# A change to a kernel

A Trainium2 kernel in raw Bass. Each change is traced through the code before it is run; then its result is given, and at the end why.

## The inputs

From the reference program:

~~~python
kernel_name = 'mk_dlrm_tower_d1_rec_r8_5dce54'
~~~

The reference program's inputs, by name, type and shape:

~~~text
dense_ctx: float32 [2048, 16]
ids: int32 [2048, 32]
tbl_0: float32 [1250, 256]
tbl_1: float32 [1000, 256]
tbl_2: float32 [1000, 256]
tbl_3: float32 [1000, 256]
tbl_4: float32 [12500, 256]
tbl_5: float32 [1250, 256]
tbl_6: float32 [1250, 256]
tbl_7: float32 [1000, 256]
tbl_8: float32 [12500, 256]
tbl_9: float32 [1000, 256]
tbl_10: float32 [1250, 256]
tbl_11: float32 [1000, 256]
tbl_12: float32 [12500, 256]
tbl_13: float32 [1000, 256]
tbl_14: float32 [1000, 256]
tbl_15: float32 [1000, 256]
tbl_16: float32 [12500, 256]
tbl_17: float32 [12500, 256]
tbl_18: float32 [1250, 256]
tbl_19: float32 [1000, 256]
tbl_20: float32 [1000, 256]
tbl_21: float32 [1000, 256]
tbl_22: float32 [12500, 256]
tbl_23: float32 [1250, 256]
tbl_24: float32 [1250, 256]
tbl_25: float32 [1000, 256]
tbl_26: float32 [1000, 256]
tbl_27: float32 [12500, 256]
tbl_28: float32 [1000, 256]
tbl_29: float32 [12500, 256]
tbl_30: float32 [1000, 256]
tbl_31: float32 [1000, 256]
W_top1: float32 [512, 512]
b_top1: float32 [512]
W_top2: float32 [512, 256]
b_top2: float32 [256]
W_top3: float32 [256, 1]
~~~

## The kernel

This version passes the check below. Lines that stand in the diff are not repeated here, as marked.

~~~python
import concourse.bass as bass
from concourse import mybir
# ... lines 3 to 8 stand in the diff
B = 2048
N = 32
D = 256
C = 16
H1 = 512
# ... lines 14 to 40 stand in the diff
            return stack.enter_context(nc.sbuf_tensor(name, shape, dt))
        def ps(name):
# ... lines 43 to 335 stand in the diff
        "b2": np.ascontiguousarray(np.asarray(b_top2).reshape(K2, P).T),
        "w3": np.ascontiguousarray(np.asarray(W_top3).reshape(K2, P).T),
    }
    nc = bacc.Bacc("TRN2", target_bir_lowering=False, num_devices=1)
    args = [nc.dram_tensor(n, a.shape, mybir.dt.from_np(a.dtype), kind="ExternalInput").ap()
            for n, a in arrays.items()]
    y = nc.dram_tensor("y", (1, B), F32, kind="ExternalOutput").ap()
    dlrm_tower(nc, *args, y)
    result = run_bass_kernel_spmd(nc, [arrays], core_ids=[0])
    return result.results[0]["y"].reshape(B, 1)
~~~

## The check

Each version is built for the chip and then run in the instruction-level simulator with its race detector on. The run must end, and the outputs must be finite and agree with the reference within bounds. A version can fail by a data race, a semaphore race, a deadlock, NaN or inf, wrong values, a read of memory that it has not written, or a refusal by the build. The simulator fills memory that was never written with NaN and refuses most reads of bytes that still belong to an earlier tile. The race detector takes semaphore waits and drains, with what follows from them, as order. Queue order serves between TensorE's matmuls and transposes, except in the row-tile case below; on another engine it does not order a compute instruction's write after an earlier compute instruction's read, whatever the distance. It also counts as data races, when nothing orders them, two engines on one PSUM bank and 32-partition quadrant, reads included; two matmuls from different row tiles of one tiling mode into one bank and quadrant; and two Pool instructions in which different Q7 cores both read or both write the same 16 partitions, the cores being counted from each operand's start partition. A wait on an engine's compute instruction covers its earlier compute instructions. Most reads of SBUF or PSUM bytes last written under another tensor's name are refused, padding included.

## Change 1, to the kernel above

~~~diff
--- before.py
+++ after.py
@@ -3,6 +3,8 @@
 from concourse.alu_op_type import AluOpType as ALU
 from contextlib import ExitStack
 F32 = mybir.dt.float32
+F32R = mybir.dt.float32r
+I32 = mybir.dt.int32
 U32 = mybir.dt.uint32
 ACT = mybir.ActivationFunctionType
 P = 128
@@ -14,27 +16,47 @@
 H2 = 256
 PAIRS = N * (N - 1) // 2
 FEAT = PAIRS + C
-SPT = P // N
-TPQ = 4
-TILES = B // SPT
-QUADS = TILES // TPQ
-GROUP = 512
-GROUPS = B // GROUP
-QPG = QUADS // GROUPS
-TPG = TILES // GROUPS
-RING = 8
-ROUNDS = QUADS // RING
-RPG = QPG // RING
-HALF = RPG // 2
+PAIR_AT = [r * (2 * N - r - 1) // 2 for r in range(N)]
 KD = D // P
 KF = FEAT // P
 K1 = H1 // P
 K2 = H2 // P
-PAIR_AT = [r * (2 * N - r - 1) // 2 for r in range(N)]
-T1_BANKS = N // TPQ
+NM = 2
+NG = N - NM
+VM = 1000
+KV = -(-VM // P)
+V_LAST = VM - (KV - 1) * P
+STEP = 64
+FPG = P // STEP
+TILES = NG // FPG
+STEPS = B // STEP
+BANKS = 4
+BANK = [4, 4, 4, TILES - 12]
+BLOCKS = STEP * N // P
+BPQ = 4
+SPB = P // N
+GROUP = 512
+GROUPS = B // GROUP
+SPG = GROUP // STEP
+BPG = GROUP // SPB
+UPG = SPG * BANKS
+PPG = 2 * NM
+HOTS = KV // 2
+WHOLE, EARLY, LATE = (0, BPG), (0, 96), (96, 32)
 A0 = {"t1": 0, "t2": 4, "l1": 6, "l2": 8, "l3": 9, "all": 10}
 A1 = {"t1": 0, "t2": 4, "l1": 6, "l2": 8, "all": 9}
-def dlrm_tower(nc, table, ids, base, ident, ctx_rows, w1, b1, w2, b2, w3, y):
+DENSE_PLAN = ([("t1", n, n) for n in range(8)] + [("t2", k, u) for k, u in enumerate((9, 10, 12, 13))]
+              + [("l1", m, u) for m, u in enumerate((15, 19, 21, 25))]
+              + [("l2", 0, 26), ("l2", 1, 27), ("l3", 0, 29)])
+DENSE_SOON = ([("t1", n, n) for n in range(8)] + [("t2", k, 8 + k) for k in range(4)]
+              + [("l1", m, u) for m, u in enumerate((12, 14, 16, 18))]
+              + [("l2", 0, 20), ("l2", 1, 21), ("l3", 0, 22)])
+EARLY_PLAN = ([("t1", n, 24 + n // 3) for n in range(8)] + [("t2", k, 27 + k // 2) for k in range(4)]
+              + [("l1", m, u) for m, u in enumerate((29, 29, 30, 30))]
+              + [("l2", 0, 31), ("l2", 1, 31), ("l3", 0, 31)])
+SELECT_PLAN = [("hot", p * HOTS + c, 6 * p + c) for p in range(PPG) for c in range(HOTS)] + \
+              [("sel", p, 6 * p + HOTS + 1) for p in range(PPG)]
+def dlrm_tower(nc, table, ids, base, ident, tab_m, ids_m, chunk_row, ctx_rows, w1, b1, w2, b2, w3, y):
     stack = ExitStack()
     with stack:
         def sb(name, shape, dt=F32):
@@ -43,293 +65,410 @@
             return stack.enter_context(nc.psum_tensor(name, [P, 512], F32))
         def sem(name):
             return stack.enter_context(nc.semaphore(name))
-        ids_sb = sb("ids_sb", [P, TILES], mybir.dt.int32)
-        base_sb = sb("base_sb", [P, 1])
+        ids_sb = sb("ids_sb", [P, STEPS * TILES], I32)
+        base_sb = sb("base_sb", [P, TILES])
         ident_sb = sb("ident_sb", [P, P])
-        ctx_sb = sb("ctx_sb", [P, GROUPS, SPT, C])
+        chunk_row_sb = sb("chunk_row_sb", [P, KV])
+        ids_m_sb = sb("ids_m_sb", [P, NM, B], I32)
+        ctx_sb = sb("ctx_sb", [P, GROUPS, SPB, C])
         w1_sb = sb("w1_sb", [P, KF, H1])
         b1_sb = sb("b1_sb", [P, K1])
         w2_sb = sb("w2_sb", [P, K1, H2])
         b2_sb = sb("b2_sb", [P, K2])
         w3_sb = sb("w3_sb", [P, K2])
-        row_at = sb("row_at", [P, RING * TPQ], U32)
-        rows = sb("rows", [P, RING, TPQ, D])
-        rows_t = sb("rows_t", [P, 2, KD, TPQ * P])
-        gram = sb("gram", [P, N, TPG])
-        feat = sb("feat", [P, SPT, FEAT])
+        row_at = sb("row_at", [P, 2, TILES], U32)
+        rows = sb("rows", [P, 2, TILES, D])
+        rows_t = sb("rows_t", [P, 2, KD, STEP * N])
+        tab_hi = sb("tab_hi", [P, NM, KV, D], F32R)
+        tab_lo = sb("tab_lo", [P, NM, KV, D], F32R)
+        hot = sb("hot", [P, HOTS, GROUP], F32R)
+        sel_t = sb("sel_t", [P, GROUPS, KD, NM, GROUP])
+        gram = sb("gram", [P, N, BPG])
+        tab_raw = gram[:, :, :].rearrange("p a b -> p (a b)").rearrange(
+            "p (f c d) -> p f c d", f=NM, c=KV)
+        feat = sb("feat", [P, SPB, FEAT])
+        h1 = feat
         feat_t = sb("feat_t", [P, KF, GROUP])
-        h1 = sb("h1", [P, K1, GROUP])
-        h2 = sb("h2", [P, K2, GROUP])
+        h2 = feat_t
         y_sb = sb("y_sb", [1, B])
-        turn_ps = [[ps(f"turn_ps{i}{k}") for k in range(KD)] for i in range(2)]
+        turn_ps = [ps(f"turn_ps{k}") for k in range(KD)]
         gram_ps = [ps(f"gram_ps{i}") for i in range(2)]
         dense_ps = [ps(f"dense_ps{i}") for i in range(2)]
-        ids_in = sem("ids_in")
-        ident_in = sem("ident_in")
-        consts_in = sem("consts_in")
+        sel_ps = [ps(f"sel_ps{k}") for k in range(KD)]
+        ids_in, ids_rest_in, ident_in = sem("ids_in"), sem("ids_rest_in"), sem("ident_in")
+        tab_in = [sem(f"tab_in{f}") for f in range(NM)]
+        ids_m_in, consts_in = sem("ids_m_in"), sem("consts_in")
         staged = sem("staged")
         slots_taken = sem("slots_taken")
-        landed = [sem(f"landed{s}") for s in range(RING)]
-        turned = sem("turned")
-        rows_t_dve = sem("rows_t_dve")
-        rows_t_act = sem("rows_t_act")
+        landed = [sem(f"landed{i}") for i in range(2 * BANKS)]
+        turned = [sem(f"turned{k}") for k in range(KD)]
+        kept = [sem(f"kept{k}") for k in range(KD)]
         gram_done = sem("gram_done")
         gram_kept = sem("gram_kept")
-        full0, full1 = sem("full0"), sem("full1")
-        done0, done1 = sem("done0"), sem("done1")
+        split_hi, split_lo = sem("split_hi"), sem("split_lo")
+        hot_done = sem("hot_done")
+        sel_done = sem("sel_done")
+        sel_kept = sem("sel_kept")
+        full = [sem(f"full{i}") for i in range(2)]
+        done = [sem(f"done{i}") for i in range(2)]
+        act_went_on = sem("act_went_on")
         stored = sem("stored")
+        first_of = [A0, A1]
+        def bank_view(c):
+            f0 = sum(BANK[:c]) * FPG
+            return slice(f0, f0 + BANK[c] * FPG)
         block = stack.enter_context(nc.Block())
         @block.sync
         def _(sp):
-            sp.dma_start(ids_sb[:, :], ids).then_inc(ids_in, 16)
+            early = 2 * TILES
+            sp.dma_start(ids_sb[:, 0:early], ids[:, 0:early]).then_inc(ids_in, 16)
             sp.dma_start(base_sb[:, :], base).then_inc(ids_in, 16)
             sp.dma_start(ident_sb[:, :], ident).then_inc(ident_in, 16)
+            for f in range(NM):
+                sp.dma_start(tab_raw[:, f, 0:KV - 1, :],
+                             tab_m[f, 0:(KV - 1) * P, :].rearrange("(c p) d -> p c d", p=P)
+                             ).then_inc(tab_in[f], 16)
+                sp.dma_start(tab_raw[0:V_LAST, f, KV - 1, :], tab_m[f, (KV - 1) * P:VM, :]
+                             ).then_inc(tab_in[f], 16)
+                if f == 0:
+                    sp.dma_start(chunk_row_sb[:, :], chunk_row).then_inc(ids_m_in, 16)
+                    sp.dma_start(ids_m_sb[:, :, 0:GROUP], ids_m[:, 0:GROUP].partition_broadcast(P)
+                                 ).then_inc(ids_m_in, 16)
+            sp.dma_start(ids_sb[:, early:], ids[:, early:]).then_inc(ids_rest_in, 16)
+            sp.dma_start(ids_m_sb[:, :, GROUP:], ids_m[:, GROUP:].partition_broadcast(P)
+                         ).then_inc(consts_in, 16)
             sp.dma_start(ctx_sb[:, :, :, :],
-                         ctx_rows.rearrange("(g t) (s c) -> t g s c", t=TPG, c=C)).then_inc(consts_in, 16)
+                         ctx_rows.rearrange("(g t) (s c) -> t g s c", t=BPG, c=C)).then_inc(consts_in, 16)
             sp.dma_start(w1_sb[:, :, :], w1.rearrange("(k p) n -> p k n", p=P)).then_inc(consts_in, 16)
             sp.dma_start(w2_sb[:, :, :], w2.rearrange("(k p) n -> p k n", p=P)).then_inc(consts_in, 16)
             sp.dma_start(b1_sb[:, :], b1).then_inc(consts_in, 16)
             sp.dma_start(b2_sb[:, :], b2).then_inc(consts_in, 16)
             sp.dma_start(w3_sb[:, :], w3).then_inc(consts_in, 16)
-            sp.wait_ge(done0, A0["all"] * GROUPS)
+            sp.wait_ge(done[0], A0["all"] * (GROUPS + 1))
             sp.dma_start(y, y_sb[:, :]).then_inc(stored, 16)
             sp.wait_ge(stored, 16)
         @block.gpsimd
         def _(pool):
-            with pool.Fori(0, ROUNDS) as r:
-                for s in range(RING):
-                    pool.wait_ge(staged, r * RING + (s + 1))
-                    pool.sem_inc(slots_taken, 1)
-                    for t in range(TPQ):
-                        at = s * TPQ + t
-                        nc.gpsimd.indirect_dma_start(
-                            out=rows[:, s, t, :], out_offset=None, in_=table,
-                            in_offset=bass.IndirectOffsetOnAxis(ap=row_at[:, at:at + 1], axis=0),
-                        ).then_inc(landed[s], 16)
+            with pool.Fori(0, STEPS // 2) as r:
+                for par in range(2):
+                    for c in range(BANKS):
+                        pool.wait_ge(staged, r * (2 * BANKS) + (par * BANKS + c + 1))
+                        pool.sem_inc(slots_taken, 1)
+                        for t in range(4 * c, 4 * c + BANK[c]):
+                            nc.gpsimd.indirect_dma_start(
+                                out=rows[:, par, t, :], out_offset=None, in_=table,
+                                in_offset=bass.IndirectOffsetOnAxis(ap=row_at[:, par, t:t + 1], axis=0),
+                            ).then_inc(landed[par * BANKS + c], 16)
         @block.tensor
         def _(pe):
-            def turn(s, rnd, q):
-                pe.wait_ge(landed[s], rnd * (16 * TPQ) + 16 * TPQ)
+            def turn(par, c, rnd, n):
+                pe.wait_ge(landed[par * BANKS + c], rnd * (16 * BANK[c]) + 16 * BANK[c])
+                for k in range(KD):
+                    if not isinstance(n, int) or n > 0:
+                        pe.wait_ge(kept[k], n)
+                    for t in range(BANK[c]):
+                        last = nc.tensor.transpose(turn_ps[k][:, t * P:(t + 1) * P],
+                                                   rows[:, par, 4 * c + t, k * P:(k + 1) * P],
+                                                   ident_sb[:, :])
+                    last.then_inc(turned[k], 1)
+            def multiply(par, c, q):
+                if c == 0:
+                    for k in range(KD):
+                        pe.wait_ge(kept[k], q + BANKS)
                 if not isinstance(q, int) or q >= 2:
-                    pe.wait_ge(rows_t_dve, q - 1)
-                    pe.wait_ge(rows_t_act, q - 1)
-                for k in range(KD):
-                    for t in range(TPQ):
-                        last = nc.tensor.transpose(turn_ps[s % 2][k][:, t * P:(t + 1) * P],
-                                                   rows[:, s, t, k * P:(k + 1) * P], ident_sb[:, :])
-                last.then_inc(turned, 1)
-            def gram_of(s, q, first=False):
-                pe.wait_ge(rows_t_dve, q + 1)
-                pe.wait_ge(rows_t_act, q + 1)
-                if not first:
                     pe.wait_ge(gram_kept, q - 1)
-                for t in range(TPQ):
+                for b in range(BPQ):
                     for k in range(KD):
-                        x = rows_t[:, s % 2, k, t * P:(t + 1) * P]
-                        last = nc.tensor.matmul(gram_ps[s % 2][:, t * P:(t + 1) * P], x, x,
+                        at = (c * BPQ + b) * P
+                        x = rows_t[:, par, k, at:at + P]
+                        last = nc.tensor.matmul(gram_ps[c % 2][:, b * P:(b + 1) * P], x, x,
                                                 start=(k == 0), stop=(k == KD - 1))
                 last.then_inc(gram_done, 1)
-            def pair(s, rnd, first=False):
-                q = rnd * RING + s
-                if s + 1 < RING:
-                    turn(s + 1, rnd, q + 1)
+            def select(piece, g):
+                f, half = divmod(piece, 2)
+                pe.wait_ge(hot_done, g * (PPG * HOTS) + (piece + 1) * HOTS)
+                if isinstance(g, int) and g == 0 and half == 0:
+                    pe.wait_ge(split_lo, 2 * f + 2)
+                if half == 0 and (f or not isinstance(g, int) or g):
+                    pe.wait_ge(sel_kept, g * NM + f)
+                for k in range(KD):
+                    for c in range(HOTS):
+                        v = half * HOTS + c
+                        rows_v = V_LAST if v == KV - 1 else P
+                        for tab in (tab_hi, tab_lo):
+                            last = nc.tensor.matmul(
+                                sel_ps[k][:, :], tab[0:rows_v, f, v, k * P:(k + 1) * P],
+                                hot[0:rows_v, c, :], start=(v == 0 and tab is tab_hi),
+                                stop=(v == KV - 1 and tab is tab_lo))
+                last.then_inc(sel_done, 1)
+            def dense(kind, n, d, part):
+                i = n % 2
+                end = part[0] + part[1]
+                cols = SPB * part[1]
+                if kind == "t1":
+                    if n == 0:
+                        pe.wait_ge(gram_kept, quads_of(d, part))
+                    if n > 1 or not isinstance(d, int) or d > 0:
+                        pe.wait_ge(done[i], d * first_of[i]["all"] + n // 2)
+                    for c in range(4):
+                        j = n * 4 + c
+                        if j < N - 1:
+                            last = nc.tensor.transpose(dense_ps[i][0:end, c * P:(c + 1) * P],
+                                                       gram[:, j, 0:end], ident_sb[:, :])
+                elif kind == "t2":
+                    for b in range(2):
+                        pe.wait_ge(done[b], d * first_of[b]["all"] + (first_of[b]["t2"] + n // 2))
+                    for c in range(SPB):
+                        last = nc.tensor.transpose(dense_ps[i][:, c * P:c * P + end],
+                                                   feat[0:end, c, n * P:(n + 1) * P],
+                                                   ident_sb[0:end, 0:end])
+                elif kind == "l1":
+                    for b in range(2):
+                        pe.wait_ge(done[b], d * first_of[b]["all"] + (first_of[b]["l1"] + n // 2))
+                    for k in range(KF):
+                        last = nc.tensor.matmul(dense_ps[i][:, 0:cols], w1_sb[:, k, n * P:(n + 1) * P],
+                                                feat_t[:, k, 0:cols], start=(k == 0), stop=(k == KF - 1))
+                elif kind == "l2":
+                    for b in range(2):
+                        pe.wait_ge(done[b], d * first_of[b]["all"] + first_of[b]["l2"])
+                    for k in range(K1):
+                        last = nc.tensor.matmul(dense_ps[i][:, 0:cols], w2_sb[:, k, n * P:(n + 1) * P],
+                                                h1[:, k, 0:cols], start=(k == 0), stop=(k == K1 - 1))
                 else:
-                    turn(0, rnd + 1, q + 1)
-                gram_of(s, q, first)
-            def rounds(g, start, end):
-                with pe.Fori(start, end) as i:
-                    for s in range(RING):
-                        pair(s, g * RPG + i)
-            def dense_front(g):
-                pe.wait_ge(gram_kept, g * QPG + QPG)
-                for n in range(T1_BANKS):
-                    if n % 2 == 0 and (n or not isinstance(g, int) or g):
-                        pe.wait_ge(done0, g * A0["all"] + (A0["t1"] + n // 2))
-                    if n % 2 == 1 and (n > 1 or not isinstance(g, int) or g):
-                        pe.wait_ge(done1, g * A1["all"] + (A1["t1"] + n // 2))
-                    for c in range(TPQ):
-                        j = n * TPQ + c
-                        if j < N - 1:
-                            last = nc.tensor.transpose(dense_ps[n % 2][:, c * P:(c + 1) * P],
-                                                       gram[:, j, :], ident_sb[:, :])
-                    last.then_inc((full0, full1)[n % 2], 1)
-                for k in range(KF):
-                    pe.wait_ge(done0, g * A0["all"] + (A0["t2"] + k // 2))
-                    pe.wait_ge(done1, g * A1["all"] + (A1["t2"] + k // 2))
-                    for c in range(SPT):
-                        last = nc.tensor.transpose(dense_ps[k % 2][:, c * P:(c + 1) * P],
-                                                   feat[:, c, k * P:(k + 1) * P], ident_sb[:, :])
-                    last.then_inc((full0, full1)[k % 2], 1)
-            def dense_back(g):
-                for m in range(K1):
-                    pe.wait_ge(done0, g * A0["all"] + (A0["l1"] + m // 2))
-                    pe.wait_ge(done1, g * A1["all"] + (A1["l1"] + m // 2))
-                    for k in range(KF):
-                        last = nc.tensor.matmul(dense_ps[m % 2][:, :], w1_sb[:, k, m * P:(m + 1) * P],
-                                                feat_t[:, k, :], start=(k == 0), stop=(k == KF - 1))
-                    last.then_inc((full0, full1)[m % 2], 1)
-                pe.wait_ge(done0, g * A0["all"] + A0["l2"])
-                pe.wait_ge(done1, g * A1["all"] + A1["l2"])
-                for m in range(K2):
-                    for k in range(K1):
-                        last = nc.tensor.matmul(dense_ps[m % 2][:, :], w2_sb[:, k, m * P:(m + 1) * P],
-                                                h1[:, k, :], start=(k == 0), stop=(k == K1 - 1))
-                    last.then_inc((full0, full1)[m % 2], 1)
-                pe.wait_ge(done0, g * A0["all"] + A0["l3"])
-                pe.wait_ge(done1, g * A1["all"] + A1["all"])
-                for k in range(K2):
-                    last = nc.tensor.matmul(dense_ps[0][0:1, :], w3_sb[:, k:k + 1], h2[:, k, :],
-                                            start=(k == 0), stop=(k == K2 - 1))
-                last.then_inc(full0, 1)
+                    pe.wait_ge(done[0], d * A0["all"] + A0["l3"])
+                    pe.wait_ge(done[1], d * A1["all"] + A1["all"])
+                    for k in range(K2):
+                        last = nc.tensor.matmul(dense_ps[0][0:1, 0:cols], w3_sb[:, k:k + 1],
+                                                h2[:, k, 0:cols], start=(k == 0), stop=(k == K2 - 1))
+                last.then_inc(full[i], 1)
+            def group(g, plan):
+                for u in range(UPG):
+                    i, c = divmod(u, BANKS)
+                    if not (isinstance(g, int) and g == GROUPS - 1 and i == SPG - 1):
+                        turn((i + 1) % 2, c, g * (SPG // 2) + (i + 1) // 2, g * UPG + (u + BANKS))
+                    multiply(i % 2, c, g * UPG + u)
+                    for kind, n, d, part in plan.get(u, ()):
+                        if kind == "sel":
+                            select(n, g + 1)
+                        elif kind != "hot":
+                            dense(kind, n, d, part)
             pe.wait_ge(ident_in, 16)
-            turn(0, 0, 0)
-            for s in range(RING):
-                pair(s, 0, first=(s < 2))
-            rounds(0, 1, RPG)
-            pe.wait_ge(consts_in, 16 * 6)
-            dense_front(0)
+            for p in range(PPG):
+                select(p, 0)
+            for c in range(BANKS):
+                turn(0, c, 0, c)
+            group(0, plan_of(0))
+            pe.wait_ge(consts_in, 16 * 7)
             with pe.Fori(1, GROUPS - 1) as g:
-                rounds(g, 0, HALF)
-                dense_back(g - 1)
-                rounds(g, HALF, RPG)
-                dense_front(g)
-            rounds(GROUPS - 1, 0, HALF)
-            dense_back(GROUPS - 2)
-            rounds(GROUPS - 1, HALF, RPG - 1)
-            for s in range(RING - 1):
-                pair(s, ROUNDS - 1)
-            gram_of(RING - 1, QUADS - 1)
-            dense_front(GROUPS - 1)
-            dense_back(GROUPS - 1)
+                group(g, plan_of(g))
+            group(GROUPS - 1, plan_of(GROUPS - 1))
+            for kind, n, _ in DENSE_PLAN:
+                dense(kind, n, GROUPS, LATE)
         @block.vector
         def _(dve):
-            def keep_turned(s, q):
-                dve.wait_ge(turned, q + 1)
-                nc.vector.tensor_copy(rows_t[:, s % 2, 1, :], turn_ps[s % 2][1][:, :]).then_inc(rows_t_dve, 1)
-            def stage(s, q):
-                nc.vector.tensor_scalar(row_at[:, s * TPQ:(s + 1) * TPQ], ids_sb[:, bass.ds(q * TPQ, TPQ)],
-                                        base_sb[:, 0:1], None, ALU.add).then_inc(staged, 1)
-            def keep_gram(s, q, tile):
+            def keep_turned(par, c, n):
+                dve.wait_ge(turned[1], n + 1)
+                nc.vector.tensor_copy(
+                    rows_t[:, par, 1, :].rearrange("p (s f) -> p f s", f=N)[:, bank_view(c), :],
+                    turn_ps[1][:, 0:BANK[c] * P].rearrange("p (f s) -> p f s", s=STEP)).then_inc(kept[1], 1)
+            def stage(par, c, step):
+                nc.vector.tensor_tensor(row_at[:, par, 4 * c:4 * c + BANK[c]],
+                                        ids_sb[:, bass.ds(step * TILES + 4 * c, BANK[c])],
+                                        base_sb[:, 4 * c:4 * c + BANK[c]], ALU.add).then_inc(staged, 1)
+            def keep_gram(c, q, first_block):
                 dve.wait_ge(gram_done, q + 1)
-                for c in range(SPT):
-                    block_ps = gram_ps[s % 2][c * N:(c + 1) * N, :].rearrange("p (t x) -> p t x", t=TPQ)
+                for s in range(SPB):
+                    own = gram_ps[c % 2][s * N:(s + 1) * N, :].rearrange("p (b x) -> p b x", b=BPQ)
                     last = nc.vector.tensor_copy(
-                        gram[c * N:(c + 1) * N, :, bass.ds(tile, TPQ)].rearrange("p j t -> p t j"),
-                        block_ps[:, :, c * N:(c + 1) * N])
+                        gram[s * N:(s + 1) * N, :, first_block:first_block + BPQ].rearrange("p j b -> p b j"),
+                        own[:, :, s * N:(s + 1) * N])
                 last.then_inc(gram_kept, 1)
-            def rounds(g, start, end):
-                with dve.Fori(start, end) as i:
-                    for s in range(RING):
-                        q = g * QPG + i * RING + s
-                        keep_turned(s + 1, q + 1)
-                        stage(s, q + RING)
-                        keep_gram(s, q, i * (RING * TPQ) + s * TPQ)
-            def dense_front(g):
-                for n in range(0, T1_BANKS, 2):
-                    dve.wait_ge(full0, g * A0["all"] + (A0["t1"] + n // 2 + 1))
+            def build_hot(chunk, number, g):
+                f, v = divmod(chunk, KV)
+                c = v % HOTS
+                if c == 0 and (not isinstance(number, int) or number > 0):
+                    dve.wait_ge(sel_done, number)
+                nc.vector.tensor_scalar(hot[:, c, :], ids_m_sb[:, f, bass.ds(g * GROUP, GROUP)],
+                                        chunk_row_sb[:, v:v + 1], None, ALU.is_equal).then_inc(hot_done, 1)
+            def dense(kind, n, d, part, g):
+                if n % 2:
+                    return
+                cols = SPB * part[1]
+                blocks = slice(part[0], part[0] + part[1])
+                dve.wait_ge(full[0], d * A0["all"] + (A0[kind] + n // 2 + 1))
+                if kind == "t1":
                     if n == 0:
-                        nc.vector.tensor_copy(feat[:, :, PAIRS:FEAT], ctx_sb[:, g, :, :])
-                    for c in range(TPQ):
-                        r = n * TPQ + c
-                        src = dense_ps[0][:, c * P:(c + 1) * P].rearrange("p (s i) -> p s i", s=SPT)
-                        last = nc.vector.tensor_copy(feat[:, :, PAIR_AT[r]:PAIR_AT[r] + N - 1 - r],
+                        nc.vector.tensor_copy(feat[blocks, :, PAIRS:FEAT], ctx_sb[blocks, g, :, :])
+                    for c in range(4):
+                        r = n * 4 + c
+                        src = dense_ps[0][blocks, c * P:(c + 1) * P].rearrange("p (s i) -> p s i", s=SPB)
+                        last = nc.vector.tensor_copy(feat[blocks, :, PAIR_AT[r]:PAIR_AT[r] + N - 1 - r],
                                                      src[:, :, r + 1:N])
-                    last.then_inc(done0, 1)
-                for k in range(0, KF, 2):
-                    dve.wait_ge(full0, g * A0["all"] + (A0["t2"] + k // 2 + 1))
-                    nc.vector.tensor_copy(feat_t[:, k, :], dense_ps[0][:, :]).then_inc(done0, 1)
-            def dense_back(g):
-                for m in range(0, K1, 2):
-                    dve.wait_ge(full0, g * A0["all"] + (A0["l1"] + m // 2 + 1))
-                    nc.vector.tensor_scalar(h1[:, m, :], dense_ps[0][:, :], b1_sb[:, m:m + 1], 0.0,
-                                            ALU.add, ALU.max).then_inc(done0, 1)
-                dve.wait_ge(full0, g * A0["all"] + (A0["l2"] + 1))
-                nc.vector.tensor_scalar(h2[:, 0, :], dense_ps[0][:, :], b2_sb[:, 0:1], 0.0,
-                                        ALU.add, ALU.max).then_inc(done0, 1)
-                dve.wait_ge(full0, g * A0["all"] + (A0["l3"] + 1))
-                nc.vector.tensor_copy(
-                    y_sb[0:1, bass.ds(g * GROUP, GROUP)].rearrange("p (t s) -> p s t", s=SPT),
-                    dense_ps[0][0:1, :].rearrange("p (s t) -> p s t", s=SPT)).then_inc(done0, 1)
+                elif kind == "t2":
+                    last = nc.vector.tensor_copy(
+                        feat_t[:, n, 0:cols].rearrange("p (s b) -> p s b", s=SPB),
+                        dense_ps[0][:, :].rearrange("p (s b) -> p s b", s=SPB)[:, :, blocks])
+                elif kind == "l1":
+                    last = nc.vector.tensor_scalar(h1[:, n, 0:cols], dense_ps[0][:, 0:cols],
+                                                   b1_sb[:, n:n + 1], 0.0, ALU.add, ALU.max)
+                elif kind == "l2":
+                    last = nc.vector.tensor_scalar(h2[:, n, 0:cols], dense_ps[0][:, 0:cols],
+                                                   b2_sb[:, n:n + 1], 0.0, ALU.add, ALU.max)
+                else:
+                    last = nc.vector.tensor_copy(
+                        y_sb[0:1, bass.ds(g * GROUP + part[0] * SPB, cols)].rearrange(
+                            "p (b s) -> p s b", s=SPB),
+                        dense_ps[0][0:1, 0:cols].rearrange("p (s b) -> p s b", s=SPB))
+                last.then_inc(done[0], 1)
+            def group(g, plan):
+                for u in range(UPG):
+                    i, c = divmod(u, BANKS)
+                    last_group = isinstance(g, int) and g == GROUPS - 1
+                    if not (last_group and i == SPG - 1):
+                        keep_turned((i + 1) % 2, c, g * UPG + (u + BANKS))
+                    if not (last_group and i + 3 >= SPG):
+                        stage((i + 1) % 2, c, g * SPG + (i + 3))
+                    keep_gram(c, g * UPG + u, u * BPQ)
+                    for kind, n, d, part in plan.get(u, ()):
+                        if kind == "hot":
+                            build_hot(n, (g + 1) * PPG + n // HOTS, g + 1)
+                        elif kind != "sel":
+                            dense(kind, n, d, part, d if part is WHOLE else GROUPS - 1)
             dve.wait_ge(ids_in, 32)
-            nc.vector.tensor_scalar(row_at[:, :], ids_sb[:, 0:RING * TPQ], base_sb[:, 0:1], None,
-                                    ALU.add).then_inc(staged, RING)
-            keep_turned(0, 0)
-            rounds(0, 0, RPG)
-            dve.wait_ge(consts_in, 16 * 6)
-            dense_front(0)
+            for par in range(2):
+                nc.vector.tensor_tensor(row_at[:, par, :], ids_sb[:, par * TILES:(par + 1) * TILES],
+                                        base_sb[:, :], ALU.add).then_inc(staged, BANKS)
+            dve.wait_ge(ids_m_in, 32)
+            for p in range(PPG):
+                f, half = divmod(p, 2)
+                if half == 0:
+                    for chunks, valid in ((slice(0, KV - 1), P), (slice(KV - 1, KV), V_LAST)):
+                        dve.wait_ge(split_hi, 2 * f + (1 if valid == P else 2))
+                        nc.vector.tensor_tensor(tab_lo[0:valid, f, chunks, :], tab_raw[0:valid, f, chunks, :],
+                                                tab_hi[0:valid, f, chunks, :].bitcast(F32),
+                                                ALU.subtract).then_inc(split_lo, 1)
+                for c in range(HOTS):
+                    build_hot(p * HOTS + c, p, 0)
+            dve.wait_ge(ids_rest_in, 16)
+            for c in range(BANKS):
+                keep_turned(0, c, c)
+                stage(0, c, 2)
+            dve.wait_ge(consts_in, 16 * 7)
+            group(0, plan_of(0))
             with dve.Fori(1, GROUPS - 1) as g:
-                rounds(g, 0, HALF)
-                dense_back(g - 1)
-                rounds(g, HALF, RPG)
-                dense_front(g)
-            rounds(GROUPS - 1, 0, HALF)
-            dense_back(GROUPS - 2)
-            rounds(GROUPS - 1, HALF, RPG - 1)
-            for s in range(RING):
-                q = (ROUNDS - 1) * RING + s
-                if s + 1 < RING:
-                    keep_turned(s + 1, q + 1)
-                keep_gram(s, q, (RPG - 1) * RING * TPQ + s * TPQ)
-            dense_front(GROUPS - 1)
-            dense_back(GROUPS - 1)
+                group(g, plan_of(g))
+            group(GROUPS - 1, plan_of(GROUPS - 1))
+            for kind, n, _ in DENSE_PLAN:
+                dense(kind, n, GROUPS, LATE, GROUPS - 1)
         @block.scalar
         def _(act):
-            def keep_turned(s, q):
-                act.wait_ge(turned, q + 1)
-                nc.scalar.copy(rows_t[:, s % 2, 0, :], turn_ps[s % 2][0][:, :]).then_inc(rows_t_act, 1)
-            def rounds(g, start, end):
-                with act.Fori(start, end) as i:
-                    for s in range(RING):
-                        keep_turned(s + 1, g * QPG + i * RING + (s + 1))
-            def dense_front(g):
-                for n in range(1, T1_BANKS, 2):
-                    act.wait_ge(full1, g * A1["all"] + (A1["t1"] + n // 2 + 1))
-                    for c in range(TPQ):
-                        r = n * TPQ + c
+            def keep_turned(par, c, n, g, i):
+                act.wait_ge(turned[0], n + 1)
+                last = nc.scalar.copy(
+                    rows_t[:, par, 0, :].rearrange("p (s f) -> p f s", f=N)[:, bank_view(c), :],
+                    turn_ps[0][:, 0:BANK[c] * P].rearrange("p (f s) -> p f s", s=STEP))
+                if c == BANKS - 1:
+                    if i == 0:
+                        act.wait_ge(sel_kept, g * NM + NM)
+                        act.sem_inc(act_went_on, 1)
+                    last = nc.scalar.copy(
+                        rows_t[:, par, :, :].rearrange("p k (s f) -> p k f s", f=N)[:, :, NG:N, :],
+                        sel_t[:, bass.ds(g, 1), :, :, i * STEP:(i + 1) * STEP].rearrange(
+                            "p g k f s -> p (g k) f s"))
+                last.then_inc(kept[0], 1)
+            def keep_selected(f, g, number):
+                act.wait_ge(sel_done, number * 2 + 2)
+                act.sem_inc(act_went_on, 1)
+                for k in range(KD):
+                    last = nc.scalar.copy(
+                        sel_t[:, bass.ds(g, 1), k, f, :].rearrange("p g s -> p (g s)"), sel_ps[k][:, :])
+                last.then_inc(sel_kept, 1)
+            def dense(kind, n, d, part):
+                if n % 2 == 0:
+                    return
+                cols = SPB * part[1]
+                blocks = slice(part[0], part[0] + part[1])
+                act.wait_ge(full[1], d * A1["all"] + (A1[kind] + n // 2 + 1))
+                if kind == "t1":
+                    for c in range(4):
+                        r = n * 4 + c
                         if r < N - 1:
-                            src = dense_ps[1][:, c * P:(c + 1) * P].rearrange("p (s i) -> p s i", s=SPT)
-                            last = nc.scalar.copy(feat[:, :, PAIR_AT[r]:PAIR_AT[r] + N - 1 - r],
+                            src = dense_ps[1][blocks, c * P:(c + 1) * P].rearrange("p (s i) -> p s i", s=SPB)
+                            last = nc.scalar.copy(feat[blocks, :, PAIR_AT[r]:PAIR_AT[r] + N - 1 - r],
                                                   src[:, :, r + 1:N])
-                    last.then_inc(done1, 1)
-                for k in range(1, KF, 2):
-                    act.wait_ge(full1, g * A1["all"] + (A1["t2"] + k // 2 + 1))
-                    nc.scalar.copy(feat_t[:, k, :], dense_ps[1][:, :]).then_inc(done1, 1)
-            def dense_back(g):
-                for m in range(1, K1, 2):
-                    act.wait_ge(full1, g * A1["all"] + (A1["l1"] + m // 2 + 1))
-                    nc.scalar.activation(h1[:, m, :], dense_ps[1][:, :], ACT.Relu,
-                                         bias=b1_sb[:, m:m + 1]).then_inc(done1, 1)
-                act.wait_ge(full1, g * A1["all"] + (A1["l2"] + 1))
-                nc.scalar.activation(h2[:, 1, :], dense_ps[1][:, :], ACT.Relu,
-                                     bias=b2_sb[:, 1:2]).then_inc(done1, 1)
-            keep_turned(0, 0)
-            rounds(0, 0, RPG)
-            act.wait_ge(consts_in, 16 * 6)
-            dense_front(0)
+                elif kind == "t2":
+                    last = nc.scalar.copy(
+                        feat_t[:, n, 0:cols].rearrange("p (s b) -> p s b", s=SPB),
+                        dense_ps[1][:, :].rearrange("p (s b) -> p s b", s=SPB)[:, :, blocks])
+                elif kind == "l1":
+                    last = nc.scalar.activation(h1[:, n, 0:cols], dense_ps[1][:, 0:cols], ACT.Relu,
+                                                bias=b1_sb[:, n:n + 1])
+                else:
+                    last = nc.scalar.activation(h2[:, n, 0:cols], dense_ps[1][:, 0:cols], ACT.Relu,
+                                                bias=b2_sb[:, n:n + 1])
+                last.then_inc(done[1], 1)
+            def group(g, plan):
+                for u in range(UPG):
+                    i, c = divmod(u, BANKS)
+                    if not (isinstance(g, int) and g == GROUPS - 1 and i == SPG - 1):
+                        at = (g, i + 1) if i + 1 < SPG else (g + 1, 0)
+                        keep_turned((i + 1) % 2, c, g * UPG + (u + BANKS), *at)
+                    for kind, n, d, part in plan.get(u, ()):
+                        if kind == "sel":
+                            if n % 2:
+                                keep_selected(n // 2, g + 1, (g + 1) * NM + n // 2)
+                        elif kind != "hot":
+                            dense(kind, n, d, part)
+            for f in range(NM):
+                act.wait_ge(tab_in[f], 32)
+                for chunks, valid in ((slice(0, KV - 1), P), (slice(KV - 1, KV), V_LAST)):
+                    nc.scalar.copy(tab_hi[0:valid, f, chunks, :], tab_raw[0:valid, f, chunks, :]
+                                   ).then_inc(split_hi, 1)
+            for f in range(NM):
+                keep_selected(f, 0, f)
+            for c in range(BANKS):
+                keep_turned(0, c, c, 0, 0)
+            act.wait_ge(consts_in, 16 * 7)
+            group(0, plan_of(0))
             with act.Fori(1, GROUPS - 1) as g:
-                rounds(g, 0, HALF)
-                dense_back(g - 1)
-                rounds(g, HALF, RPG)
-                dense_front(g)
-            rounds(GROUPS - 1, 0, HALF)
-            dense_back(GROUPS - 2)
-            rounds(GROUPS - 1, HALF, RPG - 1)
-            for s in range(1, RING):
-                keep_turned(s, (ROUNDS - 1) * RING + s)
-            dense_front(GROUPS - 1)
-            dense_back(GROUPS - 1)
+                group(g, plan_of(g))
+            group(GROUPS - 1, plan_of(GROUPS - 1))
+            for kind, n, _ in DENSE_PLAN:
+                dense(kind, n, GROUPS, LATE)
+def plan_of(g):
+    pieces = []
+    if not isinstance(g, int):
+        pieces = [(k, n, u, g - 1, WHOLE) for k, n, u in DENSE_PLAN]
+    elif g == GROUPS - 1:
+        pieces = [(k, n, u, g - 1, WHOLE) for k, n, u in DENSE_SOON]
+        pieces += [(k, n, u, g, EARLY) for k, n, u in EARLY_PLAN]
+    if not isinstance(g, int) or g < GROUPS - 1:
+        pieces += [(k, n, u, None, None) for k, n, u in SELECT_PLAN]
+    plan = {}
+    for kind, n, unit, d, part in pieces:
+        plan.setdefault(unit, []).append((kind, n, d, part))
+    return plan
+def quads_of(d, part):
+    if isinstance(d, int) and d >= GROUPS - 1:
+        return (GROUPS - 1) * UPG + (part[0] + part[1]) // BPQ
+    return d * UPG + UPG
 def kernel(dense_ctx, ids, W_top1, b_top1, W_top2, b_top2, W_top3, **tables):
     import numpy as np
     import concourse.bacc as bacc
     from concourse.bass_utils import run_bass_kernel_spmd
-    parts = [np.asarray(tables[f"tbl_{f}"]) for f in range(N)]
+    parts = [np.asarray(tables[f"tbl_{f}"]) for f in range(NG)]
     first = np.cumsum([0] + [t.shape[0] for t in parts[:-1]])
+    ids = np.asarray(ids)
     arrays = {
         "table": np.concatenate(parts, axis=0),
-        "ids": np.ascontiguousarray(np.asarray(ids).reshape(TILES, SPT * N).T),
-        "base": np.tile(first, SPT).reshape(P, 1).astype(np.float32),
+        "ids": np.ascontiguousarray(ids[:, :NG].reshape(STEPS, STEP, TILES, FPG)
+                                    .transpose(3, 1, 0, 2).reshape(P, STEPS * TILES)),
+        "base": np.repeat(first.reshape(TILES, FPG).T, STEP, axis=0).astype(np.float32),
         "ident": np.eye(P, dtype=np.float32),
-        "ctx_rows": np.asarray(dense_ctx).reshape(TILES, SPT * C),
+        "tab_m": np.stack([np.asarray(tables[f"tbl_{f}"]) for f in range(NG, N)]),
+        "ids_m": np.ascontiguousarray(ids[:, NG:].T),
+        "chunk_row": (np.arange(KV)[None, :] * P + np.arange(P)[:, None]).astype(np.float32),
+        "ctx_rows": np.asarray(dense_ctx).reshape(B // SPB, SPB * C),
         "w1": np.asarray(W_top1),
         "b1": np.ascontiguousarray(np.asarray(b_top1).reshape(K1, P).T),
         "w2": np.asarray(W_top2),
~~~

### Trace

1. The diff, in order.
   - Constants: NG = 30 gathered fields, NM = 2 selected ones. TILES = 15, STEPS = 32, BANK = [4,4,4,3], SPB = 4, BPG = 128, UPG = 32, KV = 8, V_LAST = 104, HOTS = 4.
   - Plans: DENSE_PLAN, DENSE_SOON, EARLY_PLAN and SELECT_PLAN spread dense and select work over 32 units per group.
   - Buffers: new `tab_hi`, `tab_lo`, `hot`, `sel_t`, `ids_m_sb`. `tab_raw` is a view of `gram`, `h1` is `feat`, `h2` is `feat_t`. `gram` stays one `[P, N, BPG]` buffer.
   - PSUM: turn, gram, dense and sel, two banks each.
   - Semaphores: per-half `turned`/`kept`, split, hot and sel counters, `full`/`done` lists.
   - Queues: sync loads tables; Pool gathers 15 tiles per step; PE, DVE and ACT run `group(g, plan)`.
   - Host: new `ids`, `base`, `tab_m`, `ids_m` and `chunk_row` arrays.

2. Space, in bytes per partition. Small items: ids_sb 1920, base 60, ident 512, chunk_row 32, ctx 1024, row_at 120, b1/b2/w3 32, which is 3700. Large items: ids_m 16384, w1 8192, w2 4096, rows 30720, rows_t 32768, tab_hi and tab_lo 32768, hot 8192, sel_t 32768, gram 16384, feat 8192, feat_t 8192, y 8192, which is 206848. The total is 210548. The Trainium skill's SBUF page gives about 208 KiB usable, 212992, so about 2.4 KB is spare. PSUM uses exactly 8 banks.

3. Does the `gram` alias survive the prelude? `tab_raw` needs 2·8·256 = 4096 elements and `gram` has 32·128 = 4096, under one name. ACT reads it after `tab_in[f]` ≥ 32; DVE reads it after `split_hi`, which follows ACT's wait. The first `keep_gram` waits for `gram_done`. PE reaches that only after `select`, which waited for `split_lo` up to 4, so both readers are finished. Rows 104 to 127 of chunk 7 are never written, and the reads stop at `rows_v` = 104.

4. Select counts. `hot_done` rises by 4 per piece; piece p of group 0 waits for 4(p+1). `build_hot` with c = 0 waits `sel_done` ≥ number, so a `hot` slot is rewritten only after PE used it. Piece 2 of group 0 waits `sel_kept` ≥ 1, given by `keep_selected(0)` after `sel_done` ≥ 2. No cycle appears. The float32r operands are produced as F32R by ACT and DVE and sit in SBUF.

5. Gather and turn counts. Staging releases 4 units per step. `landed` for a bank rises by 16·BANK[c] per round, matching the wait. A later round's DMAs need `staged`, which DVE gives after `turned[1]`, hence after PE waited for the earlier landing. A semaphore mix-up on `landed` is closed by that. `multiply` at c = 0 waits `kept[k]` ≥ q+4: at q = 0 this is 4, supplied by the four prelude turns.

6. Rewriting `rows_t`: step i+1 goes into parity (i+1)%2. The turn for it is issued by PE after the multiplies of step i−1, and ACT and DVE wait for that turn. A wait on a PE compute instruction covers its earlier ones, so this closes.

7. Dense counts: `done[0]` gets 4+2+2+1+1 = 10 and `done[1]` 4+2+2+1 = 9 per pass, matching A0 and A1. `h1` over `feat` is written after `full` from l1, which follows all t2 reads. `h2` over `feat_t` follows all l1 reads. Seven DMAs increment `consts_in`, matching 16·7.

8. Question: with t1 now spread over units 0 to 7 of the next group, who still writes `gram`? In the Fori body, `plan_of(g)` gives `("t1", n, n)` with d = g−1, WHOLE. PE runs, per unit, `turn`, then `multiply`, then the dense pieces. Take g = 1, u = 0, so q = 32.
   - PE: `multiply` ends with `last.then_inc(gram_done, 1)`, making it 33. Then t1 n = 0 runs `pe.wait_ge(gram_kept, quads_of(d, part))`, which is 0·32+32 = 32, and transposes `gram[:, j, 0:end]` for j = 0..3, end = 128.
   - DVE: `keep_gram(c, g * UPG + u, u * BPQ)` waits `gram_done` ≥ 33, then writes `gram[s * N:(s + 1) * N, :, first_block:first_block + BPQ]` with first_block = 0: blocks 0 to 3, every j.
   The same bytes are involved: `gram[:, 0..3, 0:4]` is read by PE and written by DVE.

9. Does anything order the pair in step 8? DVE's wait is met by the multiply, which PE issues before the transposes, so the write does not follow the read. PE's wait is for 32, while this copy raises `gram_kept` to 33, so the read does not precede or follow it by that semaphore. The `done[0]` wait at n = 0 is d·10 = 0. DVE's `full[0]` wait lies in `dense`, after `keep_gram` in its stream. `kept[1]` is raised before `keep_gram`, so it says nothing about it either. Nothing orders the two.

10. Later trips of the same pass make it certain damage. At u = 2, t1 n = 2 waits `done[0]` ≥ 1, which DVE raises after `keep_gram` of unit 0. PE then reads `gram[:, 8..11, 0:128]`, whose blocks 0 to 3 already hold group 1 instead of group 0. At n = 7 still more leading blocks may be replaced. There is no second `gram` buffer: the declaration is single and the write index has no group parity. The removed `dense_front` ran all of t1 between the round loops, where the next group's Gram multiplies followed it on PE; the new interleaving loses that.

11. The last group: DENSE_SOON uses the same t1 units, so g = 3 repeats the conflict with d = 2. EARLY t1 at u = 24 waits `gram_kept` ≥ 96+24 = 120 and reads blocks 0:96 while DVE writes blocks from 96 on, which is disjoint. LATE reads 0:128 after 128 quads; its t2 also reads partitions 0:96 of `feat`, written earlier and finite, and the copies keep only blocks 96:128.

12. Weighing: the build appears to fit, the prelude and group 0 order correctly, and no wait is unreachable. The unordered PE read and DVE write on `gram`, first at unit 0 of group 1, exist on every schedule. Stale or mixed features would also give wrong values, but the race detector should object before outputs are compared. The forecast is a data race on SBUF.

Verdict before the run: it fails with a data race (chance of passing: 4 in 100).

### Result

The version failed with a data race.

~~~text
RaceCondition: Single-core race (core 0)
WRITE(gram) without proper synchronization with prior op READ(gram) which is PE instruction #671, but this WRITE is only synchronized with PE instructions through #670.
Prior Instruction I-1077 :  PE Matmult wait:S[done0]>=R[PE_tmp_1074] out=[dt.float32@dense_ps0_set:[[512, 128], [1, 128]]] in=[dt.float32@ident_sb_set:[[128, 128], [1, 128]], dt.float32@gram_set:[[4096, 128], [1, 128]]] start_tensor_calc=True stop_tensor_calc=True is_transpose=True tile_size=(128, 128) tile_position=(0, 0) 
Current Instruction I-3293 : DVE TensorCopy wait:S[gram_done]>=R[DVE_tmp_3290] out=[dt.float32@gram_set:[[4096, 32], [1, 4], [128, 32]]] in=[dt.float32@gram_ps0_set:[[512, 32], [128, 4], [1, 32]]] 
~~~

## Trying a fix

Steps 8 and 9 found this: READ(gram) is PE's `t1` transpose #671 (I-1077, into `dense_ps0`), WRITE(gram) is DVE's `keep_gram` (I-3293). Its `gram_done` wait covers PE only through #670. All `t1` reads must precede the next group's first multiply; step 11's `DENSE_SOON` needs the same.

~~~diff
--- before.py
+++ after.py
@@ -46,8 +46,8 @@
 A0 = {"t1": 0, "t2": 4, "l1": 6, "l2": 8, "l3": 9, "all": 10}
 A1 = {"t1": 0, "t2": 4, "l1": 6, "l2": 8, "all": 9}
-DENSE_PLAN = ([("t1", n, n) for n in range(8)] + [("t2", k, u) for k, u in enumerate((9, 10, 12, 13))]
+DENSE_PLAN = ([("t1", n, -1) for n in range(8)] + [("t2", k, u) for k, u in enumerate((9, 10, 12, 13))]
               + [("l1", m, u) for m, u in enumerate((15, 19, 21, 25))]
               + [("l2", 0, 26), ("l2", 1, 27), ("l3", 0, 29)])
-DENSE_SOON = ([("t1", n, n) for n in range(8)] + [("t2", k, 8 + k) for k in range(4)]
+DENSE_SOON = ([("t1", n, -1) for n in range(8)] + [("t2", k, 8 + k) for k in range(4)]
               + [("l1", m, u) for m, u in enumerate((12, 14, 16, 18))]
               + [("l2", 0, 20), ("l2", 1, 21), ("l3", 0, 22)])
@@ -243,4 +243,6 @@
                 last.then_inc(full[i], 1)
             def group(g, plan):
+                for kind, n, d, part in plan.get(-1, ()):
+                    dense(kind, n, d, part)
                 for u in range(UPG):
                     i, c = divmod(u, BANKS)
@@ -322,4 +324,6 @@
                 last.then_inc(done[0], 1)
             def group(g, plan):
+                for kind, n, d, part in plan.get(-1, ()):
+                    dense(kind, n, d, part, d)
                 for u in range(UPG):
                     i, c = divmod(u, BANKS)
@@ -409,4 +413,6 @@
                 last.then_inc(done[1], 1)
             def group(g, plan):
+                for kind, n, d, part in plan.get(-1, ()):
+                    dense(kind, n, d, part)
                 for u in range(UPG):
                     i, c = divmod(u, BANKS)
~~~

PE now issues all eight `t1` pieces before unit 0's multiply, so the `gram_done` wait of every overwriting `keep_gram` covers them. PE, DVE and ACT take the pieces in the same order; counts and space stay unchanged, and the `gram_kept` wait is met by copies that DVE issues earlier. No cycle appears. The remaining risk is a fault in the paths after group 0, above all the EARLY and LATE split, whose reads and writes of `gram` look disjoint. Chance of passing: 85 in 100.

The patched version passed the check.

The run confirms that all `t1` pieces of the previous group before unit 0's multiply end the race; the patched version was not run on a chip. It cures the fault and gives up the spread of `t1` over units 0 to 7. "All `t1` reads must precede" is too strong as a general rule: a second `gram` buffer would do where there is space for its 16384 bytes, which step 2's spare does not give here. Another place is between unit 0's turn and its multiply. The `DENSE_SOON` line was not tested alone.

## Why change 1 failed

The check's text gives the rule: a wait on an engine's compute instruction covers its earlier compute instructions, so work that PE issues after the counted multiply stays outside it. The first kernel's `dense_front` finished `t1` before PE issued the next group's Gram matmuls. A chip would be harmed: `t1` n = 2 waits for a `done[0]` that DVE raises after overwriting blocks 0 to 3.

The trace in hindsight. Steps 8 and 9 decided it. PE's count agrees: 64 for the prelude selects, 30 for the prelude turns, 240, 256 and 64 for group 0's turns, multiplies and selects, then 8 and 8 in unit 0, which is 670 before the first `t1` transpose. Step 10's mixed features and step 11's repeat in the last group follow from the code, but the run stopped at the race before either. The patched version moves `t1` in `DENSE_SOON` too. Its pass supports the fit in step 2, the ordering of steps 3 to 6, and step 11's EARLY and LATE split, whose lines it leaves alone.

To carry over. When compute work that reads a single buffer on one engine is interleaved with the next group's producers on another engine, check that some wait before each overwrite covers the last read: it must count that read, a later compute instruction of the reading engine, or something ordered after one of them, and not only the matmul just before the read.
